# A change to a kernel

A Trainium2 kernel in raw Bass. Each change is traced through the code before it is run; then its result is given, and at the end why.

## The inputs

The reference program's inputs, by name, type and shape:

~~~text
L0_attn_x: float32 [2, 1024, 128]
L0_attn_wq: float32 [128, 128]
L0_attn_bq: float32 [128]
L0_attn_wk: float32 [128, 128]
L0_attn_bk: float32 [128]
L0_attn_wv: float32 [128, 128]
L0_attn_bv: float32 [128]
L0_attn_wo: float32 [128, 128]
L0_attn_bo: float32 [128]
L0_ffn_w1_w: float32 [512, 128]
L0_ffn_w1_s: float32 [512]
L0_ffn_w2_w: float32 [512, 128]
L0_ffn_w2_s: float32 [512]
L0_ffn_h1_w: float32 [512, 512]
L0_ffn_h1_s: float32 [512]
L0_ffn_h2_w: float32 [512, 512]
L0_ffn_h2_s: float32 [512]
L0_ffn_w3_w: float32 [128, 512]
L0_ffn_w3_s: float32 [128]
~~~

## The kernel

This version passes the check below. Parts that the changes do not touch are left out, as marked.

~~~python
from contextlib import ExitStack
import concourse.bass as bass
from concourse import mybir
ALU = mybir.AluOpType
ACT = mybir.ActivationFunctionType
AX = mybir.AxisListType
F32 = mybir.dt.float32
F32R = mybir.dt.float32r
BF16 = mybir.dt.bfloat16
P = 128
B, L, D = 2, 1024, 128
H, DH = 16, 8
HID = 512
TOK = B * L
SCALE = 1.0 / H ** 0.5
EPS = 1e-5
C = 512
NC_ = TOK // C
HG = 4
NG = H // HG
G_ALL = B * NG
QC = L // C
ARENA = 16512
SLOT_BYTES = 16384
LATE_AT = ARENA + 6 * SLOT_BYTES + TOK * 4 + 3 * D * 4
U_ALL = G_ALL * QC
KT = L // P
PARTS = 3
HALVES = 2
ROWS = DH * HALVES * HALVES
GROUP = 64
MROWS = GROUP
TROWS = MROWS - PARTS
PAIR = HG // 2
QT = C // P
TURNS = HG * QT
LEAD = 9
THALF = 10
PER = 4
STEPS = PER * KT
ITERS = U_ALL // PER
LOAD_INC = [16 * 8, 16 * 4]
STORE_INC = 16 * HALVES
MROW_INC = 32
MT = HID // P
TILES = C // P
FIRST_BANKS, LATE_BANK = [7, 0, 6, 1], 5
MAX_BANK = 2
JOB_BANKS = [0, 1, 6, 7]
HALF = C // 2
HALVES_ALL = 2 * U_ALL * KT
SCORES = U_ALL * KT * HG
TAIL = (U_ALL * TURNS - TURNS - LEAD + 1) // 2 + 1
TURN_AT = {2 * KT * (w - 1) + THALF: w for w in range(1, U_ALL)}
def heads(n):
    return ((1, 0, 3, 2), (1, 3, 0, 2))[n // HG >= TAIL][n % HG]
# ... lines 57 to 59 left out
    def place(key):
        bank = order.pop(0)
        order.append(bank)
        plan[key] = bank, last.get(bank)
        last[bank] = key
# ... lines 65 to 84 left out
PLAN = bank_plan()
WO_BANK, X1T_BANK, INEXACT_BANK = [2, 3, 6, 7], [2, 4, 6, 7], 4
GATE_BANK, GELU_BANK = 0, 4
W3_BANK, BACK_BANK = [6, 6, 0, 6, 2], [7, 7, 1, 7, 3]
SLICE = {"w1": 0, "w2": 1, "h1": 2, "h2": 2 + MT, "w3": 2 + 2 * MT}
SLICES = 3 + 2 * MT
LATE = SLICES + TOK // P * D // HID
PIECE = LATE // (ITERS - 1)
FLAGGED = 8
W_STEPS = range(0, 2 * SLICES, 2)
STAGES = [(name, 2 * b + c) for b in range(B) for name in ("gate", "h1", "h2") for c in range(2)]
SLOT = dict(zip(STAGES, (0, 1, 2, 3, 0, 1, 2, 3, 0, 1, 2, 3)))
GELUS = [s for s in STAGES if s[0] != "gate"]
RING = 4
MOVES = [(0, 0, 8), (1, 0, 6), (1, 6, 7), (1, 7, 8)]
MOVED = [16 * HG * ((u1 - u0 + QC - 1) // QC) for _, u0, u1 in MOVES]
PIECES = [(0, 0, 4), (1, 0, 4), (2, 0, 4), (3, 0, 2), (3, 2, 4)]
JOBS = [("k", 0), ("k", 1), ("q", 0), ("q", 1), ("k", 2), ("k", 3), ("q", 2), ("q", 3)]
EARLY = 4
WARM, FILL = 9, 6
def head_of(t):
    return 2 * (t % 2) + t % TURNS // (2 * QT), t % TURNS // 2 % QT
def build(nc, xT, wqT, wkT, wvT, woT, bq, bk, bv, bo, late,
          w1s, w2s, h1s, h2s, w3s, k_dram, q_dram, den_dram, out):
    with ExitStack() as ctx:
        def sb(name, shape, dt=F32):
            return ctx.enter_context(nc.sbuf_tensor(name, shape, dt))
        def sem(name):
            return ctx.enter_context(nc.semaphore(name))
        arena = [sb(f"arena{n}", [P, PARTS * MT * TOK], BF16) for n in range(2)]
        xT_sb = sb("xT_sb", [P, TOK])
        wq_sb, wk_sb, wv_sb = (sb(f"w{n}_sb", [P, D]) for n in "qkv")
        wo_sb = wq_sb
        late_sb = sb("late_sb", [P, LATE, HID])
        w_sb = late_sb[:, 0:SLICES, :]
        xres = late_sb[:, SLICES:LATE, :].rearrange("p n (a d) -> p (n a) d", d=D)
        w_high = sb("w_high", [P, SLICES, HID])
        w_low = nc.alloc_sbuf_tensor_at("w_low", [P, SLICES, HID], F32, offset=LATE_AT)
        bq_sb, bk_sb = sb("bq_sb", [P, 1]), sb("bk_sb", [P, 1])
        bv_bc, bo_bc = (sb(n, [P, D]) for n in ("bv_bc", "bo_bc"))
        s3_sb = sb("s3_sb", [P, 1])
        s_sb = {n: sb(f"{n}_sb", [P, MT]) for n in ("w1s", "w2s", "h1s", "h2s")}
        ident, ident_bf = sb("ident", [P, P]), sb("ident_bf", [P, P], BF16)
        hid = [nc.alloc_sbuf_tensor_at(f"hid{n}", [P, HALVES, MT, C], F32, offset=at)
               for n, at in enumerate((ARENA, ARENA + SLOT_BYTES, ARENA + 2 * SLOT_BYTES, ARENA + 5 * SLOT_BYTES))]
        qx = nc.alloc_sbuf_tensor_at("qx", [P, 2, QC, PAIR, C], F32R, offset=ARENA)
        kx = nc.alloc_sbuf_tensor_at("kx", [P, 2, PAIR, L], F32R, offset=ARENA + 2 * QC * PAIR * C * 4)
        low = arena[0][:, 8 * PAIR * L:].bitcast(F32).rearrange("p (n t) -> p n t", n=2)
        attn = arena[1][:, 0:2 * U_ALL * C].bitcast(F32).rearrange("p (u c) -> p u c", c=C)
        probs = arena[1][:, 2 * U_ALL * C:].bitcast(F32).rearrange("p (s h c) -> p s h c", s=2, h=HG)
        prt = sb("prt", [P, 4 * TOK], BF16)
        high = prt[:, 0:4 * TOK].bitcast(F32).rearrange("p (n t) -> p n t", n=2)
        part = {n: (high[:, a], low[:, a]) for a, n in enumerate("qk")}
        proj = late_sb[:, 0:4, :]
        den = prt[:, 0:2 * TOK].bitcast(F32)
        x1T = prt[:, 2 * TOK:4 * TOK].bitcast(F32).rearrange("p (s j t) -> p s j t", s=2, j=HALVES)
        attn_c = xT_sb
        den_c = [sb(f"den_c{n}", [P, (u1 - u0) * C * HG // P]) for n, (_, u0, u1) in enumerate(MOVES)]
        v_sb = sb("v_sb", [P, G_ALL, KT, HG * DH])
        v_pad = sb("v_pad", [P, 2, KT, HG, 32])
        gate, zT = (v_pad[:, :, :, :, :].rearrange("p s k h e -> p (s k h e)")[:, n * 2 * C:(n + 1) * 2 * C]
                    .rearrange("p (s c) -> p s c", s=2) for n in range(2))
        negmax = sb("negmax", [P, 2, TURNS])
        zeros = sb("zeros", [P, TURNS])
        mrest = sb("mrest", [P, TURNS])
# ... lines 150 to 162 left out
        ps = ctx.enter_context(nc.psum_tensor("ps", [P, 8, C], F32))
        def turned(w):
            return ps[:, PLAN["max", w][0], :].bitcast(BF16)[:, 0:P]
# ... lines 166 to 171 left out
        rows_set = sem("rows_set")
        ones_set = sem("ones_set")
        ident_ready = sem("ident_ready")
        job_done = sem("job_done")
        v_proj = sem("v_proj")
        split_high = sem("split_high")
        split_low = sem("split_low")
        proj_ready = sem("proj_ready")
        split_late = sem("split_late")
        warm_set = sem("warm_set")
        k_first, q_first = sem("k_first"), sem("q_first")
        v_ready = sem("v_ready")
        k_out = [sem(f"k_out{b}") for b in range(B)]
        q_out = [sem(f"q_out{c}") for c in range(NC_)]
        rows_in = [[sem(f"rows_in{s}{c}") for c in range(QC)] for s in range(2)]
        v_staged = sem("v_staged")
        max_scores = sem("max_scores")
        max_taken = sem("max_taken")
        msplit_step = sem("msplit_step")
        max_split = sem("max_split")
# ... lines 192 to 232 left out
        def half(t):
            return t.bitcast(F32R)
        def tile_before(stage, m):
            n = STAGES.index(stage)
            if n == 0:
                return []
            name, c = STAGES[n - 1]
            if name == "gate":
                return [(gate_ready, c * MT + m + 1)]
            return [(gelu_ready, GELUS.index((name, c)) * MT + m + 1)]
        block = ctx.enter_context(nc.Block())
        @block.sync
        def _(sp):
            xT_c = xT.rearrange("p (c t) -> c p t", c=NC_)
            sp.dma_start(xT_sb[:, 0:C], xT_c[0]).then_inc(in_x[0], 16)
            sp.dma_start(bk_sb[:], bk).then_inc(in_bk, 16)
            sp.dma_start(xT_sb[:, C:2 * C], xT_c[1]).then_inc(in_x[1], 16)
            sp.dma_start(bq_sb[:], bq).then_inc(in_bq, 16)
            sp.dma_start(wv_sb[:], wvT).then_inc(in_v, 16)
            for c in range(2, NC_):
                sp.dma_start(xT_sb[:, c * C:(c + 1) * C], xT_c[c]).then_inc(in_x[c], 16)
            sp.dma_start(bv_bc[:], bv.partition_broadcast(P)).then_inc(in_v, 16)
            def store_k(b, j, g0, g1, done):
                rows = slice(g0 * HG * DH, g1 * HG * DH)
                sp.dma_start(k_dram[b * NG + g0:b * NG + g1, :, :, j].rearrange("g h d t -> (g h d) t"),
                             part["k"][j][rows, b * L:(b + 1) * L]).then_inc(done, 16)
            def store_q(c, i, g0, g1, done):
                b, qc = c // QC, c % QC
                rows = slice(g0 * HG * DH, g1 * HG * DH)
                sp.dma_start(q_dram[i, qc, b * NG + g0:b * NG + g1].rearrange("g h d j t -> (g h d) j t"),
                             part["q"][i][rows, c * C:(c + 1) * C].unsqueeze(1)
                             .broadcast_to([(g1 - g0) * HG * DH, HALVES, C])).then_inc(done, 16)
            def load_k(g, slot):
                for r in range(2):
                    for i in range(HALVES):
                        at = r * GROUP + i * HALVES * DH
                        src = k_dram[bass.ds(g, 1), r * PAIR:(r + 1) * PAIR].rearrange("o h d j t -> (o d j) h t")
                        sp.dma_start(kx[at:at + HALVES * DH, slot].bitcast(F32), src).then_inc(rows_in[slot][0], 16)
            def load_q(g, slot, qc):
                for r in range(2):
                    for i in range(HALVES):
                        at = r * GROUP + i * HALVES * DH
                        src = q_dram[i, qc, bass.ds(g, 1), r * PAIR:(r + 1) * PAIR]\
                            .rearrange("o h d j t -> (o d j) h t")
                        sp.dma_start(qx[at:at + HALVES * DH, slot, qc].bitcast(F32), src)\
                          .then_inc(rows_in[slot][qc], 16)
            def load_rows(g, slot):
                load_k(g, slot)
                load_q(g, slot, 0)
                load_q(g, slot, 1)
            def load_max(i, w):
                slot, qc = w // QC % 2, w % QC
                sp.wait_ge(max_copied, i * PER + w + 1)
                for r in range(2):
                    sp.dma_start(qx[r * GROUP + TROWS:r * GROUP + MROWS, slot, qc].bitcast(F32)
                                 .rearrange("i h t -> i (h t)"),
                                 mT[PARTS * TURNS // 2 * r:PARTS * TURNS // 2 * (r + 1), w % 2, :])\
                      .then_inc(mrow_in[w % 2], 16)
            sp.wait_ge(split_high, 2)
            store_k(0, 0, 0, 1, k_first)
            sp.wait_ge(split_low, 2)
            store_k(0, 1, 0, 1, k_first)
            sp.wait_ge(k_first, STORE_INC)
            load_k(0, 0)
            sp.wait_ge(split_low, 4)
            sp.wait_ge(rows_in[0][0], LOAD_INC[0])
            for i in range(HALVES):
                store_q(1, i, 0, NG, q_out[1])
            sp.wait_ge(q_out[1], STORE_INC)
            load_q(0, 0, 1)
            for j in range(HALVES):
                store_k(0, j, 1, NG, k_out[0])
            for i in range(HALVES):
                store_q(0, i, 1, NG, q_out[0])
            sp.wait_ge(k_out[0], STORE_INC)
            sp.wait_ge(q_out[0], STORE_INC)
            load_rows(1, 1)
            load_max(0, 0)
            sp.wait_ge(split_late, 2)
            for j in range(HALVES):
                store_k(1, j, 0, NG, k_out[1])
            for c in range(QC):
                sp.wait_ge(split_late, 3 + c)
                for i in range(HALVES):
                    store_q(QC + c, i, 0, NG, q_out[QC + c])
            sp.dma_start(bo_bc[:], bo.partition_broadcast(P)).then_inc(in_mid, 16)
            sp.wait_ge(job_done, len(JOBS))
            sp.dma_start(wo_sb[:], woT).then_inc(in_mid, 16)
            for dst, src in ((s3_sb[:], w3s),
                             (s_sb["w1s"][:], w1s), (s_sb["w2s"][:], w2s),
                             (s_sb["h1s"][:], h1s), (s_sb["h2s"][:], h2s)):
                sp.dma_start(dst, src).then_inc(in_ffn, 16)
            sp.wait_ge(k_out[1], STORE_INC)
            for c in (2, 3):
                sp.wait_ge(q_out[c], STORE_INC)
            with sp.Fori(0, ITERS - 1) as i:
                load_max(i, 1)
# ... lines 330 to 338 left out
            def gather(n):
                b, u0, u1 = MOVES[n]
                sp.wait_ge(unit_out, b * 8 + u1 + 1)
                for j in range(HG):
                    row = attn[32 * j + DH:32 * j + DH + 1, b * 8 + u0:b * 8 + u1, :]
                    sp.dma_start(den_c[n][32 * j:32 * j + 32, :],
                                 row.rearrange("o u c -> o (u c)").rearrange("o (x y) -> o x y", x=32))\
                      .then_inc(den_in[n], 16)
            def spread(n):
                b, u0, u1 = MOVES[n]
                sp.wait_ge(den_ready, n + 1)
                g0, g1 = u0 // QC, (u1 + QC - 1) // QC
                t0, t1 = (0, L) if u1 - u0 >= QC else (u0 % QC * C, u0 % QC * C + C)
                dram = den_dram[b, :, g0:g1, t0:t1]
                sp.dma_start(dram, den_c[n][:, :]).then_inc(den_out, 16)
                sp.wait_ge(den_out, 16 * n + 16)
                for g in range(g0, g1):
                    sp.dma_start(den[g * HG * DH:(g + 1) * HG * DH, b * L + t0:b * L + t1],
                                 dram[:, g - g0].unsqueeze(1).broadcast_to([HG, DH, t1 - t0]))\
                      .then_inc(den_back[n], 16)
            def move(n):
                b, u0, u1 = MOVES[n]
                sp.wait_ge(unit_out, b * 8 + u1 + 1)
                for g in range(u0 // QC, (u1 + QC - 1) // QC):
                    q0, q1 = max(u0, g * QC), min(u1, g * QC + QC)
                    for j in range(HG):
                        sp.dma_start(attn_c[(g * HG + j) * DH:(g * HG + j + 1) * DH,
                                            b * L + (q0 - g * QC) * C:b * L + (q1 - g * QC) * C],
                                     attn[32 * j:32 * j + DH, b * 8 + q0:b * 8 + q1, :]
                                     .rearrange("d u c -> d (u c)")).then_inc(moved[n], 16)
# ... lines 369 to 384 left out
            def store(n, c, t0, t1):
                sp.wait_ge(out_ready, n + 1)
                at = bass.ds(c * TILES + t0, t1 - t0)
                sp.dma_start(out_t[:, at, :], xres[:, at, :]).then_inc(out_in, 16)
            for n, (c, t0, t1) in enumerate(PIECES):
                store(n, c, t0, t1)
            sp.wait_ge(out_in, 16 * len(PIECES))
        @block.scalar
        def _(act):
            act.dma_start(wk_sb[:], wkT).then_inc(in_k, 16)
            act.dma_start(wq_sb[:], wqT).then_inc(in_q, 16)
            def warm(func):
                nc.scalar.activation(warmed[:], zeros[:, 0:1], func)
            act.wait_ge(zeros_set, 1)
            nc.scalar.activation(warmed[:], zeros[:, 0:1], ACT.Exp).then_inc(unit_out, 1)
            def bias(name):
                return (bq_sb if name == "q" else bk_sb)[:, 0:1]
            def store_q_first(i):
                act.dma_start(q_dram[i, 0, 0:1].rearrange("g h d j t -> (g h d) j t"),
                              part["q"][i][0:HG * DH, 0:C].unsqueeze(1).broadcast_to([HG * DH, HALVES, C]))\
                   .then_inc(q_first, 16)
            act.wait_ge(in_bk, 16)
            for n, (name, c) in enumerate(JOBS[:EARLY]):
                if n == 2:
                    act.wait_ge(in_bq, 16)
                act.wait_ge(job_done, n + 1)
                nc.scalar.activation(part[name][0][:, c * C:(c + 1) * C].bitcast(F32R), ps[:, JOB_BANKS[n], :],
                                     ACT.Identity, bias=bias(name)).then_inc(split_high, 1)
                if (name, c) == ("q", 0):
                    act.wait_ge(split_high, n + 1)
                    store_q_first(0)
            act.wait_ge(split_low, 3)
            store_q_first(1)
            act.wait_ge(q_first, STORE_INC)
            for r in range(2):
                for i in range(HALVES):
                    at = r * GROUP + i * HALVES * DH
                    act.dma_start(qx[at:at + HALVES * DH, 0, 0].bitcast(F32),
                                  q_dram[i, 0, 0, r * PAIR:(r + 1) * PAIR].rearrange("h d j t -> (d j) h t"))\
                       .then_inc(rows_in[0][0], 16)
            for n, (name, c) in enumerate(JOBS[EARLY:]):
                act.wait_ge(job_done, EARLY + n + 1)
                nc.scalar.activation(proj[:, n, :], ps[:, JOB_BANKS[n], :], ACT.Identity, bias=bias(name))\
                  .then_inc(proj_ready, 1)
                act.wait_ge(proj_ready, n + 1)
                nc.scalar.activation(part[name][0][:, c * C:(c + 1) * C].bitcast(F32R), proj[:, n, :],
                                     ACT.Copy).then_inc(split_high, 1)
            def exp(n):
                act.wait_ge(scores, n + 1)
                nc.scalar.activation(probs[:, n // HG % 2, heads(n), :], ps[:, PLAN["score", n][0], :], ACT.Exp,
                                     scale=SCALE).then_inc(exp_done, 1)
            attn_flat = arena[1][:, 0:2 * U_ALL * C].bitcast(F32)
            def copy_max(w):
                act.wait_ge(max_turned, w + 1)
                nc.scalar.activation(mT[:, w % 2, :], turned(w), ACT.Copy).then_inc(max_copied, 1)
            copy_max(0)
            for h in range(-2, HALVES_ALL):
# ... lines 442 to 446 left out
                if h // 2 - STEPS * (ITERS - 1) in W_STEPS and h % 2 == 1:
                    n = W_STEPS.index(h // 2 - STEPS * (ITERS - 1))
                    if n == 0:
                        act.wait_ge(in_w, 16 * (ITERS - 1))
                    nc.scalar.activation(half(w_high[:, n, :]), w_sb[:, n, :], ACT.Copy).then_inc(w_rounded, 1)
                if h > 0 and h % (2 * KT) == 2 * KT - 1:
                    act.wait_ge(pv_done, h // 2 + 1)
                    nc.scalar.activation(attn_flat[:, h // (2 * KT) * C:(h // (2 * KT) + 1) * C],
                                         ps[:, PLAN["pv", h // (2 * KT)][0], :], ACT.Copy).then_inc(unit_out, 1)
            def silu(c, m):
                n = c * MT + m
                act.wait_ge(tile_mm, STAGES.index(("gate", c)) * MT + m + 1)
                if n >= 2:
                    act.wait_ge(gated, n - 1)
                nc.scalar.activation(gate[:, m % 2, :], ps[:, GATE_BANK + 2 * (m % 2), :], ACT.Silu,
                                     scale=s_sb["w1s"][:, m:m + 1]).then_inc(silu_done, 1)
            def round_gate(c, m):
                act.wait_ge(gated, c * MT + m + 1)
                nc.scalar.activation(half(hid[SLOT["gate", c]][:, 0, m, :]), hf[:, m % RING, :],
                                     ACT.Copy).then_inc(gate_high, 1)
            def gelu(name, c, m):
                act.wait_ge(tile_mm, STAGES.index((name, c)) * MT + m + 1)
                for done, count in tile_before((name, c), m):
                    act.wait_ge(done, count)
                bank, scale = ps[:, GELU_BANK + m % 2, :], s_sb[name + "s"][:, m:m + 1]
                nc.scalar.activation(hf[:, m % RING, :], bank, ACT.Gelu, scale=scale).then_inc(gelu_done, 1)
                nc.scalar.activation(half(hid[SLOT[name, c]][:, 0, m, :]), bank, ACT.Gelu, scale=scale)\
                  .then_inc(gelu_done, 1)
            def scale_out(n):
                c, t0, t1 = PIECES[n]
                act.wait_ge(w3_done, n + 1)
                if n >= 2:
                    act.wait_ge(w3_back, n - 1)
                nc.scalar.activation(zT[:, n % 2, 0:(t1 - t0) * P], ps[:, W3_BANK[n], 0:(t1 - t0) * P], ACT.Identity,
                                     scale=s3_sb[:, 0:1]).then_inc(w3_scaled, 1)
            def gate_chunk(c):
                for m in range(MT):
                    silu(c, m)
                    if m > 0:
                        round_gate(c, m - 1)
            def gelu_chunk(name, c):
                for m in range(MT):
                    gelu(name, c, m)
            warm(ACT.Silu)
            act.wait_ge(in_ffn, 80)
            gate_chunk(0)
            round_gate(0, MT - 1)
# ... lines 494 to 513 left out
        def _(pool):
            nc.gpsimd.memset(zeros[:], 0.0).then_inc(zeros_set, 1)
            nc.gpsimd.memset(ones[:], 1.0).then_inc(ones_set, 1)
            pool.wait_ge(ones_set, 1)
            for slot in range(2):
                for r in range(2):
                    at = slice(r * GROUP + ROWS, (r + 1) * GROUP)
                    nc.gpsimd.memset(kx[at, slot].bitcast(F32), 1.0).then_inc(ones_set, 1)
                    pool.wait_ge(ones_set, slot * 2 + r + 2)
            nc.gpsimd.memset(power[:], -0.5).then_inc(ones_set, 1)
            nc.gpsimd.memset(v_pad[:], 1.0).then_inc(ones_set, 1)
            nc.gpsimd.memset(mpart[:], 0.0).then_inc(ones_set, 1)
            pool.wait_ge(ones_set, 8)
            nc.gpsimd.memset(ident[:], 1.0).then_inc(ident_ready, 1)
            pool.wait_ge(ident_ready, 1)
            nc.gpsimd.affine_select(out=ident[:], in_=ident[:], compare_op=ALU.is_equal, fill=0.0, base=0,
                                    pattern=[[-1, P]], channel_multiplier=1).then_inc(ident_ready, 1)
            pool.wait_ge(ident_ready, 2)
            nc.gpsimd.tensor_copy(ident_bf[:], ident[:]).then_inc(ident_ready, 1)
            pool.wait_ge(ident_ready, 3)
            def stage_v(g, slot):
                nc.gpsimd.tensor_copy(
                    v_pad[:, slot, :, :, 0:DH],
                    v_sb[:, :, :, :].rearrange("p g k (h d) -> p (g k) h d", h=HG)[:, bass.ds(g * KT, KT), :, :]
                ).then_inc(v_staged, 1)
            def split_max(i, w):
                m, rest = (t.rearrange("p (r n) -> p r n", r=2) for t in (negmax[:, w % 2, :], mrest[:]))
                none = zeros[:, :].rearrange("p (r n) -> p r n", r=2)
                parts = mpart[:, w % 2, 0:PARTS * TURNS].rearrange("p (r i n) -> p i r n", r=2, i=PARTS)
                done = i * (3 * PER) + 3 * w
                pool.wait_ge(max_taken, i * (PER * TURNS) + w * TURNS + TURNS)
                nc.gpsimd.tensor_tensor(parts[:, 0], m, none, ALU.add).then_inc(msplit_step, 1)
                pool.wait_ge(msplit_step, done + 1)
                nc.gpsimd.tensor_tensor(rest, m, parts[:, 0], ALU.subtract).then_inc(msplit_step, 1)
                pool.wait_ge(msplit_step, done + 2)
                nc.gpsimd.tensor_tensor(parts[:, 1], rest, none, ALU.add).then_inc(msplit_step, 1)
                pool.wait_ge(msplit_step, done + 3)
                nc.gpsimd.tensor_tensor(parts[:, 2], rest, parts[:, 1], ALU.subtract).then_inc(max_split, 1)
            pool.wait_ge(v_ready, 2)
            stage_v(0, 0)
            stage_v(1, 1)
            for n, (name, c) in enumerate(JOBS[EARLY:]):
                at = slice(c * C, (c + 1) * C)
                pool.wait_ge(split_high, EARLY + n + 1)
                nc.gpsimd.tensor_tensor(part[name][1][:, at], proj[:, n, :], part[name][0][:, at],
                                        ALU.subtract).then_inc(split_late, 1)
            split_max(0, 0)
            pool.wait_ge(v_ready, NC_)
            def left_w(n):
                pool.wait_ge(w_rounded, n + 1)
                nc.gpsimd.tensor_tensor(half(w_low[:, n, :]), w_sb[:, n, :], w_high[:, n, :],
                                        ALU.subtract).then_inc(w_left, 1)
            with pool.Fori(0, ITERS - 1) as i:
                split_max(i, 1)
                split_max(i, 2)
                pool.wait_ge(pv_done, i * STEPS + STEPS // 2)
                stage_v(i * 2 + 2, 0)
                split_max(i, 3)
                split_max(i, 4)
                pool.wait_ge(pv_done, i * STEPS + STEPS)
                stage_v(i * 2 + 3, 1)
            def rstds(n, slot, k):
                pool.wait_ge(var_ready, n + 1)
                nc.gpsimd.tensor_scalar(veps[:, slot, 0:k], mv[:, slot, 0:k, 1], EPS, None, ALU.add)\
                  .then_inc(pow_step, 1)
                pool.wait_ge(pow_step, n + 1)
                nc.gpsimd.tensor_tensor(rstd[:, slot, 0:k], veps[:, slot, 0:k], power[:, 0:k], ALU.pow)\
                  .then_inc(rstd_ready, 1)
            def left_gate(c):
                dst = hid[SLOT["gate", c]]
                for m in range(MT):
                    pool.wait_ge(gate_high, c * MT + m + 1)
                    nc.gpsimd.tensor_tensor(half(dst[:, 1, m, :]), hf[:, m % RING, :], dst[:, 0, m, :],
                                            ALU.subtract).then_inc(gate_ready, 1)
            for k in range(STEPS):
# ... lines 589 to 592 left out
                if k == KT:
                    pool.wait_ge(in_mid, 32)
                    nc.gpsimd.tensor_tensor(xres[:], xres[:],
                                            bo_bc[:, :].unsqueeze(1).broadcast_to([P, TOK // P, D]),
# ... lines 597 to 610 left out
        def _(dve):
            def split(n):
                name, c = JOBS[n]
                at = slice(c * C, (c + 1) * C)
                dve.wait_ge(split_high, n + 1)
                nc.vector.scalar_tensor_tensor(
                    out=part[name][1][:, at].bitcast(F32R), in0=ps[:, JOB_BANKS[n % 4], :],
                    scalar=(bq_sb if name == "q" else bk_sb)[:, 0:1], in1=part[name][0][:, at],
                    op0=ALU.add, op1=ALU.subtract).then_inc(split_low, 1)
            def no_rows(slot):
                for r in range(2):
                    at = slice(r * GROUP + ROWS, (r + 1) * GROUP)
                    nc.vector.memset(qx[at, slot].bitcast(F32), 0.0).then_inc(rows_set, 1)
            nc.vector.memset(hf[:, 0, 0:C // 2], 0.0).then_inc(warm_set, 1)
            no_rows(0)
            dve.wait_ge(in_bk, 16)
            dve.wait_ge(in_bq, 16)
            for n in range(EARLY):
                split(n)
            dve.wait_ge(in_v, 32)
            for c in range(NC_):
                dve.wait_ge(v_proj, c + 1)
                b, k0 = c // (NC_ // B), (c % (NC_ // B)) * TILES
                nc.vector.tensor_tensor(
                    v_sb[:, b * NG:(b + 1) * NG, k0:k0 + TILES, :],
                    ps[:, MAX_BANK + c, :].rearrange("p (t g e) -> p g t e", t=TILES, g=NG),
                    bv_bc[:, :].rearrange("p (g e) -> p g e", g=NG).unsqueeze(2)
                    .broadcast_to([P, NG, TILES, HG * DH]),
                    ALU.add).then_inc(v_ready, 1)
            no_rows(1)
            def turn(i, t):
                dve.wait_ge(max_scores, i * (PER * TURNS) + t + 1)
                if t % TURNS == 0 and t >= 2 * TURNS:
                    dve.wait_ge(max_split, i * PER + t // TURNS - 1)
                bank = MAX_BANK + 2 * (t % 2)
                h, q = head_of(t)
                nc.vector.tensor_reduce(negmax[:, t // TURNS % 2, h * QT + q:h * QT + q + 1],
                                        ps[:, bank:bank + 2, :], AX.XY, ALU.max, negate=True)\
                  .then_inc(max_taken, 1)
            for t in range(TURNS + LEAD):
# ... lines 651 to 655 left out
            def invert(n):
                dve.wait_ge(den_in[n], 64)
                nc.vector.reciprocal(den_c[n][:], den_c[n][:]).then_inc(den_ready, 1)
            def norm(c):
                if c == 0:
                    dve.wait_ge(den_back[0], 16 * NG)
                    dve.wait_ge(moved[0], MOVED[0])
                if c == QC:
                    dve.wait_ge(den_back[1], 16 * (NG - 1))
                    dve.wait_ge(moved[1], MOVED[1])
                if c >= QC:
# ... lines 667 to 671 left out
            def flag(n0, n1):
                dve.wait_ge(w_left, n1)
                nc.vector.tensor_scalar(nonzero[:, 0:n1 - n0, :], w_low[:, n0:n1, :], 0.0, None,
                                        ALU.not_equal).then_inc(flagged, 1)
# ... lines 676 to 688 left out
            def normalize(n, slot, dst):
                dve.wait_ge(rstd_ready, n + 1)
                for t in range(dst.shape[1]):
                    ins = nc.vector.tensor_scalar(dst[:, t, :], z[:, slot, t, :], mv[:, slot, t, 0:1],
                                                  rstd[:, slot, t:t + 1], ALU.subtract, ALU.mult)
                return ins
            def first_stats(c):
                dve.wait_ge(wo_done, c + 1)
                if c == 0:
                    dve.wait_ge(xres_ready, 1)
                statistics(c, c % 2, ps[:, WO_BANK[c], :], xres[:, c * TILES:(c + 1) * TILES, :])
            def first_apply(c):
                if c == 0:
                    dve.wait_ge(v_staged, G_ALL)
                normalize(c, c % 2, x1[:, c * TILES:(c + 1) * TILES, :]).then_inc(x1_ready, 1)
            def split_x1(c):
                bank = ps[:, X1T_BANK[c], :]
                dve.wait_ge(x1_turned, c + 1)
                if c >= 2:
                    dve.wait_ge(tile_mm, (STAGES.index(("gate", c - 2)) + 1) * MT)
                nc.vector.tensor_copy(half(x1T[:, c % 2, 0, :]), bank).then_inc(x1_split, 1)
                dve.wait_ge(x1_split, 2 * c + 1)
                nc.vector.tensor_tensor(half(x1T[:, c % 2, 1, :]), bank, x1T[:, c % 2, 0, :], ALU.subtract)\
                  .then_inc(x1_split, 1)
            def gate_tile(c, m):
                n = c * MT + m
                dve.wait_ge(silu_done, n + 1)
                for done, count in tile_before(("gate", c), m):
                    dve.wait_ge(done, count)
                nc.vector.scalar_tensor_tensor(
                    out=hf[:, m % RING, :], in0=ps[:, GATE_BANK + 2 * (m % 2) + 1, :],
                    scalar=s_sb["w2s"][:, m:m + 1], in1=gate[:, m % 2, :],
                    op0=ALU.mult, op1=ALU.mult).then_inc(gated, 1)
            def left_gelu(name, c, m):
                n, dst = GELUS.index((name, c)) * MT + m, hid[SLOT[name, c]]
                dve.wait_ge(gelu_done, 2 * n + 2)
                nc.vector.tensor_tensor(half(dst[:, 1, m, :]), hf[:, m % RING, :], dst[:, 0, m, :],
                                        ALU.subtract).then_inc(gelu_ready, 1)
# ... lines 727 to 778 left out
            def last_stats(n):
                c, t0, t1 = PIECES[n]
                dve.wait_ge(w3_back, n + 1)
                statistics(n + NC_, n % 2, ps[:, BACK_BANK[n], 0:(t1 - t0) * P],
                           x1[:, c * TILES + t0:c * TILES + t1, :])
            def last_apply(n):
                c, t0, t1 = PIECES[n]
                normalize(n + NC_, n % 2, xres[:, c * TILES + t0:c * TILES + t1, :]).then_inc(out_ready, 1)
# ... lines 787 to 808 left out
        def _(pe):
            def busy(n, bank, cols=C):
                for _ in range(n):
                    nc.tensor.matmul(ps[:, bank, 0:cols], nonzero[:, 0, 0:P], nonzero[:, 0, 0:cols],
                                     start=True, stop=True)
            def job(n):
                name, c = JOBS[n]
                pe.wait_ge(in_x[c], 16)
                if n >= EARLY:
                    pe.wait_ge(split_low, n - EARLY + 1)
                nc.tensor.matmul(ps[:, JOB_BANKS[n % 4], :], (wq_sb if name == "q" else wk_sb)[:],
                                 xT_sb[:, c * C:(c + 1) * C], start=True, stop=True).then_inc(job_done, 1)
# ... lines 821 to 826 left out
            job(2)
            job(3)
            pe.wait_ge(in_v, 32)
            for c in range(NC_):
                pe.wait_ge(in_x[c], 16)
                for t in range(TILES):
                    ins = nc.tensor.matmul(ps[:, MAX_BANK + c, t * P:(t + 1) * P],
                                           xT_sb[:, c * C + t * P:c * C + (t + 1) * P], wv_sb[:],
                                           start=True, stop=True)
                ins.then_inc(v_proj, 1)
            for n in range(EARLY, len(JOBS)):
                job(n)
            pe.wait_ge(proj_ready, 1)
            busy(FILL, FIRST_BANKS[1])
            def turn(t, part):
                slot, qc, (h, q) = t // (QC * TURNS) % 2, t // TURNS % QC, head_of(t)
                at, h = slice(h // PAIR * GROUP, h // PAIR * GROUP + TROWS), h % PAIR
                if part == 0:
                    if t >= 2:
                        pe.wait_ge(max_taken, t - 1)
                    if t % TURNS == 0:
                        pe.wait_ge(rows_in[slot][qc], (t // (PER * TURNS) + 1) * LOAD_INC[qc])
                ins = nc.tensor.matmul(ps[:, MAX_BANK + 2 * (t % 2) + part, :],
                                       qx[at, slot, qc, h, q * P:(q + 1) * P],
                                       kx[at, slot, h, part * C:(part + 1) * C], start=True, stop=True)
                if part == 1:
                    ins.then_inc(max_scores, 1)
            def bank_free(prior):
                if prior is None:
                    return
                kind, n = prior
                if kind == "max":
                    pe.wait_ge(max_copied, n + 1)
                elif kind == "score":
                    pe.wait_ge(exp_done, n + 1)
                elif kind == "unit":
                    pe.wait_ge(unit_out, n + 2)
                else:
                    pe.wait_ge(max_taken, n)
            def turn_max(w):
                pe.wait_ge(max_split, w + 1)
                bank_free(PLAN["max", w][1])
                nc.tensor.transpose(turned(w), mpart[:, w % 2, :], ident_bf[:])\
                  .then_inc(max_turned, 1)
            def score(n):
                w, kt, h = n // (KT * HG), n // HG % KT, heads(n)
                slot, qc = w // QC % 2, w % QC
                bank, prior = PLAN["score", n]
                bank_free(prior)
                if n % (KT * HG) == 0:
                    pe.wait_ge(mrow_in[w % 2], (w // 2 + 1) * MROW_INC)
                at = slice(h // PAIR * GROUP, h // PAIR * GROUP + MROWS)
                nc.tensor.matmul(ps[:, bank, :], kx[at, slot, h % PAIR, kt * P:(kt + 1) * P],
                                 qx[at, slot, qc, h % PAIR, :], start=True, stop=True)\
                  .then_inc(scores, 1)
            def product(h):
                w, kt, part = h // (2 * KT), h // 2 % KT, h % 2
                if part == 0:
                    if kt == 0 and w % QC == 0:
                        pe.wait_ge(v_staged, w // QC + 1)
                    pe.wait_ge(exp_done, h // 2 * HG + HG)
                    if kt == 0:
                        bank_free(PLAN["pv", w][1])
                at = slice(part * HALF, (part + 1) * HALF)
                for n in range(HG):
                    ins = nc.tensor.matmul(ps[32 * n:32 * n + 32, PLAN["pv", w][0], at], v_pad[:, w // QC % 2, kt, n, :],
                                           probs[:, h // 2 % 2, n, at], start=(kt == 0 and part == 0),
                                           stop=(kt == KT - 1 and part == 1),
                                           tile_position=(0, 32 * n))
                if part == 1:
                    ins.then_inc(pv_done, 1)
            pe.wait_ge(v_ready, NC_)
            pe.wait_ge(rows_set, 2)
            pe.wait_ge(ones_set, 3)
            for t in range(TURNS + LEAD - 2):
                turn(t, 0)
                turn(t, 1)
                busy(1, FIRST_BANKS[1])
                busy(1, FIRST_BANKS[1], C // 2)
                if t == TURNS + 2:
                    pe.wait_ge(ident_ready, 3)
                    pe.wait_ge(proj_ready, EARLY)
                    turn_max(0)
            pe.wait_ge(rows_set, 4)
            pe.wait_ge(ones_set, 5)
            def out_proj(c):
                pe.wait_ge(chunk_normed, c + 1)
                if c == 0:
                    pe.wait_ge(in_mid, 32)
                    pe.wait_ge(max_taken, U_ALL * TURNS)
                if c == 2:
                    pe.wait_ge(unit_out, U_ALL + 1)
                for t in range(TILES):
                    at = slice(c * C + t * P, c * C + (t + 1) * P)
                    ins = nc.tensor.matmul(ps[:, WO_BANK[c], t * P:(t + 1) * P], attn_c[:, at], wo_sb[:],
                                           start=True, stop=True)
                ins.then_inc(wo_done, 1)
            def turn_x1(c):
                pe.wait_ge(x1_ready, c + 1)
                if X1T_BANK[c] == INEXACT_BANK:
                    pe.wait_ge(inexact_set, 1)
                for t in range(TILES):
                    ins = nc.tensor.transpose(ps[:, X1T_BANK[c], t * P:(t + 1) * P],
                                              x1[:, c * TILES + t, :], ident[:])
                ins.then_inc(x1_turned, 1)
            def count(n0, n1):
                pe.wait_ge(flagged, 1 if n0 == 0 else 2)
                for n in range(n0, n1):
                    ins = nc.tensor.matmul(ps[0:1, INEXACT_BANK, :], ones[:], nonzero[:, n - n0, :],
                                           start=(n == 0), stop=(n == SLICES - 1))
                ins.then_inc(counted, 1)
            BEHIND = {STEPS - 11: (out_proj, 0), STEPS - 10: (out_proj, 1),
# ... lines 939 to 957 left out
                def product(n, a, j, k, start, stop):
                    stationary, moving = operands(n, a, j, k)
                    return nc.tensor.matmul(dsts[n], half(stationary), half(moving), start=start, stop=stop)
# ... lines 961 to 973 left out
            def weight(a, n, cols):
                return (w_high, w_low)[a][:, n, cols]
            def gate_tile(c, m):
                n = c * MT + m
                if m == 0:
                    pe.wait_ge(x1_split, 2 * c + 2)
                if n >= 2:
                    pe.wait_ge(gated, n - 1)
                cols, bank = slice(m * P, (m + 1) * P), GATE_BANK + 2 * (m % 2)
                product_sums([ps[:, bank, :], ps[:, bank + 1, :]], 1,
                             lambda n, a, j, k: (weight(a, SLICE[("w1", "w2")[n]], cols), x1T[:, c % 2, j, :]))\
                    .then_inc(tile_mm, 1)
            def gelu_tile(name, c, m):
# ... lines 987 to 991 left out
                def operands(_, a, j, k):
                    if m == 0 and a == 0 and j == 0:
                        if name == "h1":
                            pe.wait_ge(gate_ready, c * MT + k + 1)
                        else:
                            pe.wait_ge(gelu_ready, GELUS.index(before) * MT + k + 1)
                    return weight(a, SLICE[name] + k, cols), src[:, j, k, :]
                product_sums([ps[:, GELU_BANK + m % 2, :]], MT, operands).then_inc(tile_mm, 1)
            def w3_products(n):
                c, t0, t1 = PIECES[n]
                src, at = hid[SLOT["h2", c]], slice(t0 * P, t1 * P)
                if n == 0:
                    pe.wait_ge(x1_split, 2 * NC_)
                if n in (1, 3):
                    pe.wait_ge(w3_scaled, 1 if n == 1 else 2)
                def operands(_, a, j, k):
                    if t0 == 0 and a == 0 and j == 0:
                        pe.wait_ge(gelu_ready, GELUS.index(("h2", c)) * MT + k + 1)
                    return weight(a, SLICE["w3"], slice(k * D, (k + 1) * D)), src[:, j, k, at]
                product_sums([ps[:, W3_BANK[n], 0:(t1 - t0) * P]], MT, operands).then_inc(w3_done, 1)
            def w3_turn_back(n):
                c, t0, t1 = PIECES[n]
                pe.wait_ge(w3_scaled, n + 1)
                if n in (1, 3):
                    pe.wait_ge(z_ready, NC_ + (1 if n == 1 else 2))
                for t in range(t1 - t0):
                    at = slice(t * P, (t + 1) * P)
                    ins = nc.tensor.transpose(ps[:, BACK_BANK[n], at], zT[:, n % 2, at], ident[:])
                ins.then_inc(w3_back, 1)
            AFTER = {("h1", 0, 1): (out_proj, 2), ("h1", 1, 1): (out_proj, 3),
# ... lines 1022 to 1040 left out
def kernel(L0_attn_x, L0_attn_wq, L0_attn_bq, L0_attn_wk, L0_attn_bk, L0_attn_wv, L0_attn_bv,
# ... lines 1042 to 1046 left out
    def columns(v, n):
        return np.ascontiguousarray(np.asarray(v).reshape(n, -1).T)
    def turned(w):
        return np.ascontiguousarray(np.asarray(w).T)
    def rows(a):
        return a.reshape(-1, P, a.shape[1]).transpose(1, 0, 2).reshape(P, -1)
# ... lines 1053 to 1067 left out
    args = {n: nc.dram_tensor(f"in_{n}", a.shape, F32, kind="ExternalInput").ap() for n, a in arrays.items()}
    k_dram = nc.dram_tensor("parts_k", (G_ALL, HG, DH, HALVES, L), F32, kind="Internal").ap()
    q_dram = nc.dram_tensor("parts_q", (HALVES, QC, G_ALL, HG, DH, HALVES, C), F32, kind="Internal").ap()
    den_dram = nc.dram_tensor("den", (B, HG, NG, L), F32, kind="Internal").ap()
    out = nc.dram_tensor("out", (TOK, D), F32, kind="ExternalOutput").ap()
# ... lines 1073 to 1076 left out
~~~

## The check

Each version is built for the chip and then run in the instruction-level simulator with its race detector on. The run must end, and the outputs must be finite and agree with the reference within bounds. A version can fail by a data race, a semaphore race, a deadlock, NaN or inf, wrong values, a read of memory that it has not written, or a refusal by the build. The simulator fills memory that was never written with NaN and refuses most reads of bytes that still belong to an earlier tile.

## Change 1, to the kernel above

~~~diff
--- before.py
+++ after.py
@@ -22,7 +22,7 @@
 QC = L // C
 ARENA = 16512
 SLOT_BYTES = 16384
-LATE_AT = ARENA + 6 * SLOT_BYTES + TOK * 4 + 3 * D * 4
+LATE_AT = ARENA + 7 * SLOT_BYTES + TOK * 4 + 3 * D * 4
 U_ALL = G_ALL * QC
 KT = L // P
 PARTS = 3
@@ -101,8 +101,12 @@
 PIECES = [(0, 0, 4), (1, 0, 4), (2, 0, 4), (3, 0, 2), (3, 2, 4)]
 JOBS = [("k", 0), ("k", 1), ("q", 0), ("q", 1), ("k", 2), ("k", 3), ("q", 2), ("q", 3)]
 EARLY = 4
+FIRST_HEADS = (0, 2, 1, 3)
 WARM, FILL = 9, 6
+LATE_JOBS = (1, 4, 7, 10)
 def head_of(t):
+    if t < TURNS:
+        return FIRST_HEADS[t // QT], t % QT
     return 2 * (t % 2) + t % TURNS // (2 * QT), t % TURNS // 2 % QT
 def build(nc, xT, wqT, wkT, wvT, woT, bq, bk, bv, bo, late,
           w1s, w2s, h1s, h2s, w3s, k_dram, q_dram, den_dram, out):
@@ -111,7 +115,9 @@
             return ctx.enter_context(nc.sbuf_tensor(name, shape, dt))
         def sem(name):
             return ctx.enter_context(nc.semaphore(name))
-        arena = [sb(f"arena{n}", [P, PARTS * MT * TOK], BF16) for n in range(2)]
+        arena0 = sb("arena0", [P, PARTS * MT * TOK], BF16)
+        prt = sb("prt", [P, 4 * TOK], BF16)
+        arena = [arena0, sb("arena1", [P, PARTS * MT * TOK], BF16)]
         xT_sb = sb("xT_sb", [P, TOK])
         wq_sb, wk_sb, wv_sb = (sb(f"w{n}_sb", [P, D]) for n in "qkv")
         wo_sb = wq_sb
@@ -126,15 +132,13 @@
         s_sb = {n: sb(f"{n}_sb", [P, MT]) for n in ("w1s", "w2s", "h1s", "h2s")}
         ident, ident_bf = sb("ident", [P, P]), sb("ident_bf", [P, P], BF16)
         hid = [nc.alloc_sbuf_tensor_at(f"hid{n}", [P, HALVES, MT, C], F32, offset=at)
-               for n, at in enumerate((ARENA, ARENA + SLOT_BYTES, ARENA + 2 * SLOT_BYTES, ARENA + 5 * SLOT_BYTES))]
+               for n, at in enumerate((ARENA, ARENA + SLOT_BYTES, ARENA + 2 * SLOT_BYTES, ARENA + 6 * SLOT_BYTES))]
         qx = nc.alloc_sbuf_tensor_at("qx", [P, 2, QC, PAIR, C], F32R, offset=ARENA)
         kx = nc.alloc_sbuf_tensor_at("kx", [P, 2, PAIR, L], F32R, offset=ARENA + 2 * QC * PAIR * C * 4)
-        low = arena[0][:, 8 * PAIR * L:].bitcast(F32).rearrange("p (n t) -> p n t", n=2)
         attn = arena[1][:, 0:2 * U_ALL * C].bitcast(F32).rearrange("p (u c) -> p u c", c=C)
         probs = arena[1][:, 2 * U_ALL * C:].bitcast(F32).rearrange("p (s h c) -> p s h c", s=2, h=HG)
-        prt = sb("prt", [P, 4 * TOK], BF16)
-        high = prt[:, 0:4 * TOK].bitcast(F32).rearrange("p (n t) -> p n t", n=2)
-        part = {n: (high[:, a], low[:, a]) for a, n in enumerate("qk")}
+        parts = nc.alloc_sbuf_tensor_at("parts", [P, HALVES, 2, TOK], F32, offset=ARENA + 2 * SLOT_BYTES)
+        part = {n: (parts[:, 1, a], parts[:, 0, a]) for a, n in enumerate("qk")}
         proj = late_sb[:, 0:4, :]
         den = prt[:, 0:2 * TOK].bitcast(F32)
         x1T = prt[:, 2 * TOK:4 * TOK].bitcast(F32).rearrange("p (s j t) -> p s j t", s=2, j=HALVES)
@@ -179,7 +183,8 @@
         proj_ready = sem("proj_ready")
         split_late = sem("split_late")
         warm_set = sem("warm_set")
-        k_first, q_first = sem("k_first"), sem("q_first")
+        head_in = [sem(f"head_in{h}") for h in range(HG)]
+        rows_set_late = sem("rows_set_late")
         v_ready = sem("v_ready")
         k_out = [sem(f"k_out{b}") for b in range(B)]
         q_out = [sem(f"q_out{c}") for c in range(NC_)]
@@ -240,6 +245,10 @@
             if name == "gate":
                 return [(gate_ready, c * MT + m + 1)]
             return [(gelu_ready, GELUS.index((name, c)) * MT + m + 1)]
+        def spread_q(eng, h, j, qc, done):
+            at = h // PAIR * GROUP + j * HALVES * DH
+            eng.dma_start(qx[at:at + HALVES * DH, 0, qc, h % PAIR, :].bitcast(F32),
+                          parts[h * DH:(h + 1) * DH, :, 0, qc * C:(qc + 1) * C]).then_inc(done, 16)
         block = ctx.enter_context(nc.Block())
         @block.sync
         def _(sp):
@@ -288,24 +297,27 @@
                                  .rearrange("i h t -> i (h t)"),
                                  mT[PARTS * TURNS // 2 * r:PARTS * TURNS // 2 * (r + 1), w % 2, :])\
                       .then_inc(mrow_in[w % 2], 16)
-            sp.wait_ge(split_high, 2)
-            store_k(0, 0, 0, 1, k_first)
+            def spread_k(h, j):
+                at = h // PAIR * GROUP + j * HALVES * DH
+                sp.dma_start(kx[at:at + HALVES * DH, 0, h % PAIR, :].bitcast(F32),
+                             parts[h * DH:(h + 1) * DH, j, 1, 0:L].unsqueeze(1).broadcast_to([DH, HALVES, L]))\
+                  .then_inc(head_in[h], 16)
             sp.wait_ge(split_low, 2)
-            store_k(0, 1, 0, 1, k_first)
-            sp.wait_ge(k_first, STORE_INC)
-            load_k(0, 0)
+            for h in FIRST_HEADS:
+                for j in range(HALVES):
+                    spread_k(h, j)
             sp.wait_ge(split_low, 4)
-            sp.wait_ge(rows_in[0][0], LOAD_INC[0])
-            for i in range(HALVES):
-                store_q(1, i, 0, NG, q_out[1])
-            sp.wait_ge(q_out[1], STORE_INC)
-            load_q(0, 0, 1)
+            for h in range(HG):
+                for j in range(HALVES):
+                    spread_q(sp, h, j, 1, rows_in[0][1])
             for j in range(HALVES):
                 store_k(0, j, 1, NG, k_out[0])
-            for i in range(HALVES):
-                store_q(0, i, 1, NG, q_out[0])
+            for c in range(QC):
+                for i in range(HALVES):
+                    store_q(c, i, 1, NG, q_out[c])
             sp.wait_ge(k_out[0], STORE_INC)
-            sp.wait_ge(q_out[0], STORE_INC)
+            for c in range(QC):
+                sp.wait_ge(q_out[c], STORE_INC)
             load_rows(1, 1)
             load_max(0, 0)
             sp.wait_ge(split_late, 2)
@@ -399,10 +411,6 @@
             nc.scalar.activation(warmed[:], zeros[:, 0:1], ACT.Exp).then_inc(unit_out, 1)
             def bias(name):
                 return (bq_sb if name == "q" else bk_sb)[:, 0:1]
-            def store_q_first(i):
-                act.dma_start(q_dram[i, 0, 0:1].rearrange("g h d j t -> (g h d) j t"),
-                              part["q"][i][0:HG * DH, 0:C].unsqueeze(1).broadcast_to([HG * DH, HALVES, C]))\
-                   .then_inc(q_first, 16)
             act.wait_ge(in_bk, 16)
             for n, (name, c) in enumerate(JOBS[:EARLY]):
                 if n == 2:
@@ -411,17 +419,13 @@
                 nc.scalar.activation(part[name][0][:, c * C:(c + 1) * C].bitcast(F32R), ps[:, JOB_BANKS[n], :],
                                      ACT.Identity, bias=bias(name)).then_inc(split_high, 1)
                 if (name, c) == ("q", 0):
-                    act.wait_ge(split_high, n + 1)
-                    store_q_first(0)
-            act.wait_ge(split_low, 3)
-            store_q_first(1)
-            act.wait_ge(q_first, STORE_INC)
-            for r in range(2):
-                for i in range(HALVES):
-                    at = r * GROUP + i * HALVES * DH
-                    act.dma_start(qx[at:at + HALVES * DH, 0, 0].bitcast(F32),
-                                  q_dram[i, 0, 0, r * PAIR:(r + 1) * PAIR].rearrange("h d j t -> (d j) h t"))\
-                       .then_inc(rows_in[0][0], 16)
+                    act.wait_ge(split_low, n + 1)
+                    for h in FIRST_HEADS[:PAIR]:
+                        for j in range(HALVES):
+                            spread_q(act, h, j, 0, head_in[h])
+            for h in FIRST_HEADS[PAIR:]:
+                for j in range(HALVES):
+                    spread_q(act, h, j, 0, head_in[h])
             for n, (name, c) in enumerate(JOBS[EARLY:]):
                 act.wait_ge(job_done, EARLY + n + 1)
                 nc.scalar.activation(proj[:, n, :], ps[:, JOB_BANKS[n], :], ACT.Identity, bias=bias(name))\
@@ -552,6 +556,12 @@
             pool.wait_ge(v_ready, 2)
             stage_v(0, 0)
             stage_v(1, 1)
+            for r in range(2):
+                at = slice(r * GROUP + ROWS, (r + 1) * GROUP)
+                if r == 0:
+                    pool.wait_ge(v_staged, 2)
+                nc.gpsimd.memset(qx[at, 1].bitcast(F32), 0.0).then_inc(rows_set_late, 1)
+                pool.wait_ge(rows_set_late, r + 1)
             for n, (name, c) in enumerate(JOBS[EARLY:]):
                 at = slice(c * C, (c + 1) * C)
                 pool.wait_ge(split_high, EARLY + n + 1)
@@ -625,7 +635,7 @@
             no_rows(0)
             dve.wait_ge(in_bk, 16)
             dve.wait_ge(in_bq, 16)
-            for n in range(EARLY):
+            for n in range(EARLY - 1):
                 split(n)
             dve.wait_ge(in_v, 32)
             for c in range(NC_):
@@ -637,7 +647,7 @@
                     bv_bc[:, :].rearrange("p (g e) -> p g e", g=NG).unsqueeze(2)
                     .broadcast_to([P, NG, TILES, HG * DH]),
                     ALU.add).then_inc(v_ready, 1)
-            no_rows(1)
+            split(EARLY - 1)
             def turn(i, t):
                 dve.wait_ge(max_scores, i * (PER * TURNS) + t + 1)
                 if t % TURNS == 0 and t >= 2 * TURNS:
@@ -834,17 +844,19 @@
                                            xT_sb[:, c * C + t * P:c * C + (t + 1) * P], wv_sb[:],
                                            start=True, stop=True)
                 ins.then_inc(v_proj, 1)
-            for n in range(EARLY, len(JOBS)):
-                job(n)
-            pe.wait_ge(proj_ready, 1)
-            busy(FILL, FIRST_BANKS[1])
+            pe.wait_ge(split_low, EARLY)
+            busy(FILL, JOB_BANKS[-1])
             def turn(t, part):
                 slot, qc, (h, q) = t // (QC * TURNS) % 2, t // TURNS % QC, head_of(t)
                 at, h = slice(h // PAIR * GROUP, h // PAIR * GROUP + TROWS), h % PAIR
                 if part == 0:
                     if t >= 2:
                         pe.wait_ge(max_taken, t - 1)
-                    if t % TURNS == 0:
+                    if t < TURNS and t % QT == 0:
+                        pe.wait_ge(head_in[FIRST_HEADS[t // QT]], 64)
+                    elif t % (PER * TURNS) == 0:
+                        pe.wait_ge(rows_in[slot][qc], t // (PER * TURNS) * LOAD_INC[qc])
+                    elif t % TURNS == 0:
                         pe.wait_ge(rows_in[slot][qc], (t // (PER * TURNS) + 1) * LOAD_INC[qc])
                 ins = nc.tensor.matmul(ps[:, MAX_BANK + 2 * (t % 2) + part, :],
                                        qx[at, slot, qc, h, q * P:(q + 1) * P],
@@ -901,13 +913,19 @@
             for t in range(TURNS + LEAD - 2):
                 turn(t, 0)
                 turn(t, 1)
-                busy(1, FIRST_BANKS[1])
-                busy(1, FIRST_BANKS[1], C // 2)
+                if t in LATE_JOBS:
+                    job(EARLY + LATE_JOBS.index(t))
+                elif t - 1 not in LATE_JOBS:
+                    if t > LATE_JOBS[-1]:
+                        pe.wait_ge(proj_ready, 1)
+                    bank = JOB_BANKS[0 if t > LATE_JOBS[-1] else -1]
+                    busy(1, bank)
+                    busy(1, bank, C // 2)
                 if t == TURNS + 2:
                     pe.wait_ge(ident_ready, 3)
                     pe.wait_ge(proj_ready, EARLY)
                     turn_max(0)
-            pe.wait_ge(rows_set, 4)
+            pe.wait_ge(rows_set_late, 2)
             pe.wait_ge(ones_set, 5)
             def out_proj(c):
                 pe.wait_ge(chunk_normed, c + 1)
~~~

### Trace

1. Hunks in order.
 - `LATE_AT` moves from 6 to 7 slots.
 - `FIRST_HEADS`, `LATE_JOBS` and a new `head_of` branch for t < 16.
 - `prt` is placed between arena0 and arena1; `hid3` moves to slot 6.
 - `parts` replaces `high`/`low`.
 - Semaphores `head_in[4]` and `rows_set_late` replace `k_first`/`q_first`.
 - `spread_q` and `spread_k` copy SBUF to SBUF into qx/kx slot 0; the DRAM path for group 0 goes away.
 - The ACT queue issues q chunk 0 spreads.
 - Pool takes over zeroing qx slot 1 (`rows_set_late`).
 - DVE's `split(3)` moves after the v additions, and `no_rows(1)` goes.
 - PE puts jobs 4 to 7 inside the turns at t = 1, 4, 7, 10, changes the busy banks, and changes the waits on `rows_in`/`head_in`.

2. Layout. arena0 is 24576·2 = 49152 B, slots 0 to 2. prt is 8192·2 = 16384 B, slot 3. arena1 fills slots 4 to 6. xT (8192) and three weights (1536) follow, so late_sb begins at ARENA + 7·16384 + 8192 + 1536, which is the new `LATE_AT`. `hid3` in slot 6 is the last third of arena1, as before. `parts` is 4·8192 = 32768 B at slot 2, so it covers slots 2 and 3: low at `parts[:, 0]`, high at `parts[:, 1]`. qx occupies slot 0 and kx slot 1, with no overlap. The total does not grow.

3. Do the new rows still form all four products? `spread_q` writes 16 rows from `parts[8 rows, :, 0, ...]`, row (j, d, s) holding q part s. `spread_k` writes row (j, d, rep) holding k part j. The sum over j and s gives every pair. Both qc chunks of slot 0 use this order, and the kx layout matches. Shapes [16, 512] against [8, 2, 512] are of the kind `den` already uses with its [HG, DH, t] source. Partitions sit in dim 0 on both sides.

4. Is `head_in[h]` counted right? Two `spread_k` and two `spread_q` give 4·16 = 64, and PE waits for 64, the full count. K sources are guarded by `split_low` 2, which follows `split_high` 2 inside DVE. Q sources are guarded by `act.wait_ge(split_low, n + 1)` with n = 2, that is 3. Heads 0, 2, 1, 3 at t = 0, 4, 8, 12 each get their wait.

5. Deadlock in the early part? PE runs jobs 0 to 3, v, then `wait_ge(split_low, 4)`. DVE needs `v_proj` 1 to 4 before `split(3)`, and those come earlier on PE. ACT needs `split_low` 3, which DVE gives before v. Turns 0 and 1, ahead of job 4, wait only for `head_in[0]`. ACT's late loop starts after its spreads. No cycle.

6. PSUM. `busy` at t = 0, 3, 6, 9 and the FILL write bank 7, whose readers (ACT job 3, DVE split 3) are closed by `split_low` 4. Jobs 4, 5, 6, 7 write banks 0, 1, 6, 7 once their `split_low` is met. From t = 12 busy writes bank 0, behind `proj_ready` 1, the only late reader of bank 0. `bank_plan` is left out; its first banks see the same `proj_ready` EARLY wait at t = 18.

7. Zero rows. Pool memsets partitions 32–63 and 96–127 of qx slot 1 and waits for each. The first turn in slot 1 is t = 32; the prologue ends at t = 22 and PE then waits for `rows_set_late` 2. `load_max` for w = 2 depends on Pool's later `max_split`. Closed. Slot 0 keeps `rows_set` 2.

8. Head order. DVE and PE both use `head_of` for t < 16, so negmax column h·4+q receives the right maximum.

9. Groups 1 to 3 of batch 0 are still stored to DRAM and awaited in full (`k_out[0]`, `q_out[0]`, `q_out[1]`, each 32). Group 0 is no longer read from DRAM in the printed lines.

10. Now `rows_in`. For [0][0] the first load no longer counts, and t = 64 waits for `64 // 64 * 128` = 128, the one later load of 8 DMAs. That agrees.

11. For `rows_in[0][1]` the sync queue runs `for h in range(HG): for j in range(HALVES): spread_q(sp, h, j, 1, rows_in[0][1])`: 4·2 = 8 DMAs, each +16, total 128. The removed `load_q(0, 0, 1)` made 2·2 = 4 DMAs, total 64. `LOAD_INC = [16 * 8, 16 * 4]` is not changed, so `LOAD_INC[1]` is 64. At t = 16: slot 0, qc 1, 16 % 64 is not 0, so the last branch applies and PE waits for (0 + 1)·64 = 64.

12. Does anything else order the eight DMAs before t = 16? sync waits only for `k_out[0]` and `q_out`, other semaphores. The eight are issued back to back with no wait between them. The Trainium skill's "DMA: Bandwidth & Descriptors" page says that completion is not FIFO per issuing engine and that two DMAs in flight on one semaphore can fill each other's count. So 64 can be met by partial increments of any of the eight. Nothing closes this.

13. Even if completion were in issue order, 64 would mean only heads 0 and 1. `head_of(17)` is 2·1 + 0 = 2, so t = 17 reads `qx[64:125, 0, 1, 0]`, written by the fifth and sixth DMAs with no order. That is a data race as well.

14. The offset persists. At t = 80 the threshold is (80 // 64 + 1)·64 = 128, already reached by the first eight, so the reload of group 2's q chunk 1 (four more DMAs, in left-out lines, by the same `load_q` presumably) is not awaited either. The other uses, `rows_in[1][*]`, keep 128 and 64.

15. Weighing. Only `rows_in[0][1]` is wrong, and it is wrong on every schedule: a wait for 64 on a semaphore with eight unordered increments totalling 128. The wait at t = 16 comes first and is a wait that different increments can meet. The reads at t = 16 and 17 follow as data races. The values may well be right in simulated time, since the copies are issued long before. The forecast is a semaphore race, with a data race the close alternative if the detector takes one queue's increments as ordered.

Verdict before the run: it fails with a semaphore race (chance of passing: 4 in 100).

### Result

The version failed with a semaphore race.

~~~text
SemaphoreRace: PE (I-2893) waits for semaphore $135 rows_in01 >= 64, which can be met by SP (I-78) (incremented it to 16), SP (I-79) (incremented it to 32), SP (I-80) (incremented it to 48), SP (I-81) (incremented it to 64) and also by SP (I-82) (incremented it to 80), SP (I-83) (incremented it to 96), SP (I-84) (incremented it to 112), SP (I-85) (incremented it to 128): on hardware the wait may pass after either.
~~~

## Trying a fix

Steps 11, 12 and 14 found it: PE's wait for `rows_in01 >= 64` faces eight SP increments, I-78 to I-85, reaching 128. The first load counts as two `LOAD_INC[1]`, so slot 0, chunk 1 needs one more at every PE threshold, the reloads' included.

~~~diff
--- before.py
+++ after.py
@@ -858,5 +858,6 @@
                         pe.wait_ge(rows_in[slot][qc], t // (PER * TURNS) * LOAD_INC[qc])
                     elif t % TURNS == 0:
-                        pe.wait_ge(rows_in[slot][qc], (t // (PER * TURNS) + 1) * LOAD_INC[qc])
+                        loads = t // (PER * TURNS) + (2 if (slot, qc) == (0, 1) else 1)
+                        pe.wait_ge(rows_in[slot][qc], loads * LOAD_INC[qc])
                 ins = nc.tensor.matmul(ps[:, MAX_BANK + 2 * (t % 2) + part, :],
                                        qx[at, slot, qc, h, q * P:(q + 1) * P],
~~~

At t = 16 the wait becomes 128, the full count of the eight copies, and at t = 80, 144 and 208 it becomes 192, 256 and 320, one four-DMA reload more each time. Slot 1 keeps 64 and 128 as its first counts. All eight copies are issued after `split_low` 4, so no cycle is added. The remaining risk is a left-out wait on `rows_in` or `rows_set`, or a second race the first one hid; a pass is likely. Chance of passing: 86 in 100.

The patched version passed the check.

The pass confirms the new counts in the simulator; the patched version was not run on a chip. The patch cures the fault: PE waits for all eight copies, and the change keeps its parts. The later thresholds assume four DMAs per reload, in left-out lines; a smaller total would have left PE waiting. A semaphore of its own for the first fill, as `head_in` is for q chunk 0, would be another place to mend.

## Why change 1 failed

An increment that a wait does not count is safe when it is ordered after the wait, or after the increments that the wait counted. Here neither held. The Trainium skill's "DMA: Bandwidth & Descriptors" adds that completion is not FIFO per issuing engine. Before the change `load_q(0, 0, 1)` gave 64 in all, so the wait needed every copy.

A chip would be exposed too: stale rows could spoil a maximum. How often was not run.

The trace in hindsight. The verdict before the run was right, and its forecast put the semaphore race ahead of the data race. Step 11 decided it by the sum, step 12 by the missing order, and both hold.

Step 14 also matters to the repair: correcting only the first threshold would have left the reloads unawaited, and the patched version moves the wait at t = 80 to 192. That step rested on left-out lines for the reload of q chunk 1, and step 6 left `bank_plan` open.

The data race of step 13 is closed in the patched version by the wait for 128. The pass also leaves the checker with no objection to the layout, the late jobs and the Pool memsets of steps 2, 6 and 7.

To carry over. When the first fill of a buffer is split into a different number of DMAs on a semaphore that later fills share, add up the increments anew. Check every threshold on it, the first wait and the later ones, against the full running sum.
